# A change to a kernel

A Trainium2 kernel in raw Bass. Each change is traced through the code before it is run; then its result is given, and at the end why.

## The inputs

The reference program's inputs, by name, type and shape:

~~~text
x: float32 [2, 2048, 512]
ctx_2048: float32 [2, 154, 1024]
L0_attn_Wqkv: float32 [512, 1536]
L0_attn_bqkv: float32 [1536]
L0_attn_Wproj: float32 [512, 512]
L0_attn_bproj: float32 [512]
L0_attn_mapping: int32 [2048]
L0_xattn_Wq: float32 [512, 1024]
L0_xattn_Wkv: float32 [1024, 2048]
L0_xattn_null_kv: float32 [2, 64]
L0_xattn_Wout: float32 [1024, 512]
L0_xattn_ln_scale: float32 [512]
L0_xattn_ln_bias: float32 [512]
L0_ffn_Wr: float32 [512, 8]
L0_ffn_br: float32 [8]
L0_ffn_W1: float32 [8, 512, 512]
L0_ffn_b1: float32 [8, 512]
L0_ffn_W2: float32 [8, 512, 512]
L0_ffn_b2: float32 [8, 512]
~~~

## The kernel

This version passes the check below. Parts that the changes do not touch are left out, as marked.

~~~python
import concourse.bass as bass
from concourse import mybir
from concourse.alu_op_type import AluOpType as ALU
from contextlib import ExitStack
F32 = mybir.dt.float32
F32R = mybir.dt.float32r
I32 = mybir.dt.int32
ACT = mybir.ActivationFunctionType
AX = mybir.AxisListType
P = 128
B, M, D = 2, 2048, 512
T = B * M
NT = T // P
G = 4
NG = NT // G
KD = D // P
H1, D1, SEG, DIL, BLK = 16, 32, 128, 4, 64
NSEG = M // SEG
NKEY = SEG // DIL
# ... lines 20 to 26 left out
PW = 160
INNER = H2 * D2
KI = INNER // P
# ... lines 30 to 35 left out
def need(eng, sem, value):
    if not isinstance(value, int) or value > 0:
        eng.wait_ge(sem, value)
def hold(eng, sem, value):
    if not isinstance(value, int) or value > 0:
        eng.wait_ge(sem, value)
        eng.nop(nofuse=True)
# ... lines 43 to 47 left out
def decoder_kernel(nc, x, ctx, wqkv, bqkv, wproj, bproj, mapping, wq2, wkv2, null_kv, wout, ln_scale, ln_bias,
                   wr, br, w1, b1, w2, b2, out):
    x_rows = x.rearrange("b t d -> (b t) d")
    x_tiles = x_rows.rearrange("(n p) d -> p n d", p=P)
    out_rows = out.rearrange("b t d -> (b t) d")
    out_tiles = out_rows.rearrange("(n p) d -> p n d", p=P)
    x1_dram = nc.dram_tensor("x1_scratch", (T, D), F32, kind="Internal").ap()
    x1_tiles = x1_dram.rearrange("(n p) d -> p n d", p=P)
    slots_dram = nc.dram_tensor("slot_rows", (2 * T, ROW), F32, kind="Internal").ap()
    slot_tiles = slots_dram.rearrange("(n p) d -> p n d", p=P)
    with ExitStack() as keep:
        def sb(name, shape, dt=F32, stack=keep):
            return stack.enter_context(nc.sbuf_tensor(name, shape, dt))
        taken = []
        def sem(name):
            taken.append(nc.alloc_semaphore(name=name))
            return taken[-1]
        def release_sems():
# ... lines 66 to 72 stand in the diff
        head_mask = sb("head_mask", [P, 4])
        minus_half = sb("minus_half", [P, 4])
        rev = sb("rev", [P, E])
        token_int = sb("token_int", [P, NT], I32)
        token_f = sb("token_f", [P, NT])
# ... lines 78 to 85 left out
        stage_a = ExitStack()
        with stage_a:
            wq_h = sb("wq_h", [P, KD, D], F32R, stage_a)
            wq_l = sb("wq_l", [P, KD, D], F32R, stage_a)
            wp_h = sb("wp_h", [P, KD, D], F32R, stage_a)
            wp_l = sb("wp_l", [P, KD, D], F32R, stage_a)
            bproj_b = sb("bproj_b", [P, D], F32, stage_a)
            bq_col = sb("bq_col", [P, KD], F32, stage_a)
            k1 = sb("k1", [P, KD, B * NSEG, NKEY], F32, stage_a)
# ... lines 95 to 101 stand in the diff
                      null_kv, ln_scale, ln_bias, wr, br, slot_tiles, ident, upper, ones, head_mask, minus_half, rev,
                      token_int, token_f, bproj_b, lns_b, lnb_b, br_b, wr_sb, k2, v2_main, v2_rest,
# ... lines 104 to 110 stand in the diff
        with ExitStack() as st:
            cross_attention(nc, sem, lambda *a: sb(*a, stack=st), bank, x1_tiles, out_tiles, slots_dram, wq2, wout,
                            ident, upper, ones, minus_half, rev, token_int, token_f, lns_b, lnb_b, br_b, wr_sb, k2,
                            v2_main, v2_rest)
        keys_values.close()
        release_sems()
        with ExitStack() as st:
            experts(nc, sem, lambda *a: sb(*a, stack=st), bank, slot_tiles, out_rows, w1, b1, w2, b2, ident,
                    minus_half)
def setup(nc, sem, sb, bank, x_rows, ctx, wqkv, bqkv, wproj, bproj, mapping, wkv2, null_kv, ln_scale, ln_bias, wr, br,
          slot_tiles, ident, upper, ones, head_mask, minus_half, rev, token_int, token_f, bproj_b, lns_b, lnb_b, br_b,
          wr_sb, k2, v2_main, v2_rest, wq_h, wq_l, wp_h, wp_l, bq_col, k1, v1, idx_all, head_pick, head_spread,
# ... lines 123 to 136 left out
    v_tmp = sb("v_tmp", [P, 2, D])
    v_last = v_tmp[:, :, :].rearrange("p a d -> p (a d)")
# ... lines 139 to 150 left out
    maps_loaded, biases_loaded = sem("maps_loaded"), sem("biases_loaded")
    ctx_loaded = [sem("ctx_loaded0"), sem("ctx_loaded1"), sem("ctx_loaded_rest")]
    raw_loaded = [sem("raw_loaded0"), sem("raw_loaded1")]
    raw_high, raw_low = sem("raw_high"), sem("raw_low")
    keys_zeroed, spread_made = sem("keys_zeroed"), sem("spread_made")
    zeroed, masks, tables = sem("zeroed"), sem("masks"), sem("tables")
    ctx_zeroed, null_k_loaded, null_v_loaded = sem("ctx_zeroed"), sem("null_k_loaded"), sem("null_v_loaded")
    prefilled, empty_made, rest_placed = sem("prefilled"), sem("empty_made"), sem("rest_placed")
    turned, turned_high, turned_low = sem("turned"), sem("turned_high"), sem("turned_low")
    kv_done, block_done, kv_evac = sem("kv_done"), sem("block_done"), sem("kv_evac")
    xk_loaded, xk_stats, xk_aggr, xk_eps = sem("xk_loaded"), sem("xk_stats"), sem("xk_aggr"), sem("xk_eps")
    xk_rstd, xk_norm, v_done, v_biased = sem("xk_rstd"), sem("xk_norm"), sem("v_done"), sem("v_biased")
    v_copied, v_copied_act = sem("v_copied"), sem("v_copied_act")
# ... lines 164 to 174 left out
    CR = 3 * 2
# ... lines 176 to 178 left out
    with block as block:
        @block.sync
        def _(sp):
            def load(u):
                src, chunks, _, _ = units[u]
                need(sp, raw_low, u - 1)
                sp.dma_start(raw[:, u % 2, :].rearrange("p (k n) -> p k n", k=chunks),
                             src.rearrange("(k p) n -> p k n", p=P)).then_inc(raw_loaded[u % 2], 16)
# ... lines 187 to 192 left out
            with nc.allow_non_contiguous_dma(reason="small tables by column"):
                sp.dma_start(kmap[:, :], mapping.rearrange("(n p f) -> p n f", p=P, f=DIL)[:, :, 0])\
                    .then_inc(maps_loaded, 16)
                for b in range(B):
                    sp.dma_start(map_raw[:, b * 16:(b + 1) * 16],
                                 mapping.rearrange("(n p) -> p n", p=P)).then_inc(maps_loaded, 16)
                    sp.dma_start(seg_raw[0:1, b * 32:(b + 1) * 32],
                                 mapping.rearrange("(a n f) -> a n f", a=1, f=BLK)[:, :, 0]).then_inc(maps_loaded, 16)
            load(1)
            with nc.allow_non_contiguous_dma(reason="small biases by column"):
# ... lines 203 to 205 left out
                sp.dma_start(bproj_b[:, :], bproj.partition_broadcast(P)).then_inc(biases_loaded, 16)
# ... lines 207 to 229 left out
            sp.dma_start(slot_tiles[:, 0:NT, :],
                         empty_row[:, :].rearrange("p (a d) -> p a d", a=1).to_broadcast([P, NT, ROW]))\
# ... lines 232 to 235 left out
        def _(pool):
            pool.memset(ctx_sb[:, 2, :], 0.0).then_inc(ctx_zeroed, 1)
            pool.memset(ident[:, :], 0.0).then_inc(masks, 1)
            pool.memset(upper[:, :], 1.0).then_inc(masks, 1)
            pool.memset(head_mask[:, :], 1.0).then_inc(masks, 1)
            pool.memset(ones[:, :], 1.0).then_inc(masks, 1)
            pool.memset(minus_half[:, :], -0.5).then_inc(masks, 1)
            pool.wait_ge(masks, 5)
            pool.affine_select(out=ident[:, :], in_=ident[:, :], compare_op=ALU.not_equal, fill=1.0, base=0,
                               pattern=[[-1, P]], channel_multiplier=1).then_inc(masks, 1)
            pool.affine_select(out=upper[:, :], in_=upper[:, :], compare_op=ALU.is_ge, fill=0.0, base=0,
                               pattern=[[1, P]], channel_multiplier=-1).then_inc(masks, 1)
            pool.affine_select(out=head_mask[:, :], in_=head_mask[:, :], compare_op=ALU.is_ge, fill=0.0, base=0,
                               pattern=[[-32, 4]], channel_multiplier=1).then_inc(masks, 1)
            pool.wait_ge(masks, 8)
            pool.affine_select(out=head_mask[:, :], in_=head_mask[:, :], compare_op=ALU.is_ge, fill=0.0, base=31,
                               pattern=[[32, 4]], channel_multiplier=-1).then_inc(masks, 1)
            pool.iota(token_int[:, :], pattern=[[P, NT]], base=0, channel_multiplier=1).then_inc(masks, 1)
            pool.memset(v_tmp[:, 0, :], 0.0).then_inc(masks, 1)
# ... lines 255 to 261 stand in the diff
                pool.wait_ge(turned, CR + 4 * b)
                for n in range(4):
                    pool.indirect_dma_start(out=xk[:, n, :], out_offset=None, in_=x_rows,
                                            in_offset=bass.IndirectOffsetOnAxis(ap=kidx[:, b, n:n + 1], axis=0))\
                        .then_inc(xk_loaded, 16)
                pool.wait_ge(xk_eps, b + 1)
                pool.tensor_tensor(rstd[:, :], var_eps[:, :], minus_half[:, :], ALU.pow).then_inc(xk_rstd, 1)
        @block.scalar
        def _(act):
            def split(u):
# ... lines 272 to 274 left out
                act.activation(units[u][2], raw[:, u % 2, :].rearrange("p (k n) -> p k n", k=units[u][1]), ACT.Copy)\
                    .then_inc(raw_high, 1)
            def turn(r):
                act.wait_ge(turned, r + 1)
                if r < CR:
                    dst = ct_h[:, 4 * (r % 2):4 * (r % 2) + 4, (r // 2) * P:(r // 2 + 1) * P]
                else:
                    dst = xkt[(r - CR) // 4][0][:, :, ((r - CR) % 4) * P:((r - CR) % 4 + 1) * P]
                act.activation(dst, bank[r % 2][:, :].rearrange("p (k t) -> p k t", k=4), ACT.Copy)\
# ... lines 284 to 290 left out
            for n in range(NC):
                split(n + 1)
                for c in range(HB if n < KB else 3):
                    act.wait_ge(kv_done, m + 1)
                    src = bank[2 + m % 3]
# ... lines 296 to 306 left out
                    elif c < 2:
                        last = act.activation(v2_main[:, c, (n - KB) * CB:(n - KB + 1) * CB], src[:, 0:CB], ACT.Copy)
                    else:
                        act.wait_ge(spread_made, 1)
                        last = act.activation(v_last[0:64, (n - KB) * CB:(n - KB + 1) * CB], src[0:64, 0:CB], ACT.Copy)
# ... lines 312 to 317 left out
            for s in range(2):
                rows = slice(s * D2, (s + 1) * D2)
                act.activation(k2[rows, :, :, s, LC:L2],
                               null_k[rows, 0:1].rearrange("p (a b c) -> p a b c", a=1, b=1)
                               .to_broadcast([D2, B, KI, 1]), ACT.Copy, scale=SCALE2)
            split(NC + 1)
            act.wait_ge(biases_loaded, 16 * 8)
            for b in range(B):
                for c in range(KD):
                    act.wait_ge(kv_done, m + 1)
                    act.activation(k1[:, c, b * NSEG:b * NSEG + NSEG, :],
                                   bank[2 + m % 3][:, :].rearrange("p (s k) -> p s k", s=NSEG), ACT.Identity,
                                   bias=bk_col[:, c:c + 1]).then_inc(kv_evac, 1)
                    m += 1
                    if b == 0:
                        turn(CR + 4 + c)
                for n in range(4):
# ... lines 335 to 345 stand in the diff
                    split(NC + 3)
            act.wait_ge(null_v_loaded, 16 * 4 * B)
        @block.vector
        def _(dve):
# ... lines 350 to 353 left out
            def split(u):
                dve.wait_ge(raw_high, u + 1)
                dve.tensor_tensor(units[u][3], raw[:, u % 2, :].rearrange("p (k n) -> p k n", k=units[u][1]),
                                  units[u][2].bitcast(F32), ALU.subtract)\
                    .then_inc(raw_low, 1)
            def turn(r):
                dve.wait_ge(turned_high, r + 1)
                if r < CR:
                    cols = (slice(None), slice(4 * (r % 2), 4 * (r % 2) + 4), slice((r // 2) * P, (r // 2 + 1) * P))
                    high, low = ct_h[cols], ct_l[cols]
                else:
                    cols = (slice(None), slice(None), slice(((r - CR) % 4) * P, ((r - CR) % 4 + 1) * P))
                    high, low = (a[cols] for a in xkt[(r - CR) // 4])
                dve.tensor_tensor(low, bank[r % 2][:, :].rearrange("p (k t) -> p k t", k=4), high.bitcast(F32),
                                  ALU.subtract).then_inc(turned_low, 1)
            def norm(b):
# ... lines 370 to 380 left out
                for n in range(4):
                    dve.tensor_scalar(xk[:, n, :], xk[:, n, :], mv[:, n, 0:1], rstd[:, n:n + 1], ALU.subtract,
                                      ALU.mult).then_inc(xk_norm, 1)
# ... lines 384 to 402 left out
            dve.wait_ge(masks, 10)
            dve.tensor_copy(token_f[:, :], token_int[:, :])
            dve.tensor_copy(head_pick[:, :].rearrange("p (h d) -> p h d", h=4),
                            head_mask[:, :].rearrange("p (h d) -> p h d", d=1).to_broadcast([P, 4, 8]))
            dve.wait_ge(masks, 12)
            dve.tensor_copy(head_spread[:, :, :].rearrange("p c m -> p (c m)"), v_tmp[:, 0, :])\
# ... lines 409 to 422 left out
            for b in range(B):
                for n in range(4):
                    i = 4 * b + n
                    dve.wait_ge(v_done, i + 1)
                    need(dve, v_copied, i - 1)
                    need(dve, v_copied_act, i - 1)
                    dve.tensor_tensor(v_tmp[:, i % 2, :], bank[5 + i % 2][:, :], bv_b[:, :], ALU.add)\
# ... lines 430 to 440 stand in the diff
                    split(NC + 3)
        @block.tensor
        def _(pe):
            pe.wait_ge(masks, 9)
            def turn(r, src):
                need(pe, turned_low, r - 1)
                for k in range(4):
                    last = pe.transpose(bank[r % 2][:, k * P:(k + 1) * P], src(k), ident[:, :])
# ... lines 449 to 457 left out
            for n in range(NC):
                pe.wait_ge(raw_low, n + 1)
                for c in range(HB if n < KB else 3):
                    need(pe, kv_evac, m - 2)
                    for k in range(KC):
                        if n < KB:
                            w = [a[:, n % 2, k, c * P:(c + 1) * P] for a in (wc_h, wc_l)]
                            last = product(pe, bank[2 + m % 3][:, 0:CTX_COLS], w,
# ... lines 466 to 477 left out
            for b in range(B):
# ... lines 479 to 481 left out
                for c in range(KD):
                    need(pe, kv_evac, m - 2)
                    for k in range(KD):
                        w = [a[:, k, c * P:(c + 1) * P] for a in wkv_a[0]]
                        last = product(pe, bank[2 + m % 3][:, :], w, [a[:, k, :] for a in (xkt_h, xkt_l)], k == 0,
# ... lines 487 to 492 left out
                for n in range(4):
                    i = 4 * b + n
                    need(pe, v_biased, i - 1)
                    for k in range(KD):
                        t = [a[:, k, n * P:(n + 1) * P] for a in (xkt_h, xkt_l)]
# ... lines 498 to 516 stand in the diff
    at_l = sb("a_at_l", [P, 2, KD, P], F32R)
    xr = sb("a_xr", [P, G, D])
    stats = sb("a_stats", [P, G, 6])
    mv = sb("a_mv", [P, G, 2])
    var_eps = sb("a_var_eps", [P, G])
# ... lines 522 to 534 stand in the diff
        with eng.Fori(1, NG - 2) as i:
            step(i)
        for i in (NG - 2, NG - 1, NG):
            step(i)
    def there(i):
        return not isinstance(i, int) or 0 <= i < NG
    def tiled(n):
        return not isinstance(n, int) or 0 <= n < NT
# ... lines 543 to 545 left out
    with block as block:
        @block.sync
        def _(sp):
            def step(i):
                for t in range(G):
                    n = G * i + t
                    k = (t + 2) % G
                    if tiled(n - 2):
                        need(sp, s["x1_made"], n - 1)
                        sp.dma_start(x1_tiles[:, n - 2, :], xr[:, k, :]).then_inc(x1_stored[k], 16)
                    if tiled(n + 2):
                        need(sp, x1_stored[k], 16 * (i if t < 2 else i + 1))
                        sp.dma_start(xr[:, k, :], x_tiles[:, n + 2, :]).then_inc(xr_loaded[k], 16)
            step(-2)
            run(sp, step)
            for t in range(G):
# ... lines 562 to 586 stand in the diff
                    n = G * i + t
                    m, k = n + 7, (t + 3) % G
                    early = isinstance(n, int) and n < 0
                    if tiled(n + 1) and not early:
                        values(n + 1, t + 1)
                    if tiled(n + 2) and not early:
                        keys(n + 2, t)
                    if tiled(n):
                        hold(pool, xr_loaded[t], 16 * (i + 1))
                        pool.tensor_tensor(xr[:, t, :], xr[:, t, :], bproj_b[:, :], ALU.add)\
                            .then_inc(s["res_biased"], 1)
                    if there(i + 2):
                        hold(pool, s["x_turned"], G * (i + 1) + t + 1)
# ... lines 600 to 602 left out
            def gather(m, k):
                hold(pool, s["slot_tables"], m + 1)
                pool.indirect_dma_start(out=xg[:, k, :], out_offset=None, in_=x_rows,
                                        in_offset=bass.IndirectOffsetOnAxis(ap=idx[:, k:k + 1], axis=0))\
                    .then_inc(s[f"gathered{k}"], 16)
            def power(m, k):
                hold(pool, s["eps_done"], m + 1)
                pool.tensor_tensor(rstd[:, k:k + 1], var_eps[:, k:k + 1], minus_half[:, 0:1], ALU.pow)\
# ... lines 611 to 613 left out
            keys(0, 0)
            keys(1, 1)
            values(0, 0)
# ... lines 617 to 620 left out
        def _(act):
            def expo(n, t):
                need(act, s["s_shifted"], n + 1)
                act.activation(prob[:, t % G, :], prob[:, t % G, :], ACT.Exp, scale=SCALE1).then_inc(s["s_exp"], 1)
            def q_copy(i, c):
                need(act, s["q_done"], KD * i + c + 1)
                act.activation(qt[:, c, :], q_bank[c % 2][:, :], ACT.Identity, bias=bq_col[:, c:c + 1])\
# ... lines 628 to 643 stand in the diff
                        if t == 1:
                            xt_copy(i + 1, 2)
                        elif t > 1:
                            q_copy(i + 1, 2 * (t - 2))
                    if tiled(n):
                        need(act, s["recip_spread"], n + 1)
                        act.activation(recip_t[:, :], r_bank[:, :], ACT.Copy).then_inc(s["recip_evac"], 1)
                        need(act, s["a_norm"], n + 1)
                        act.activation(at_h[:, t % 2, :, :], mixed[:, :].rearrange("p (c t) -> p c t", c=KD),
                                       ACT.Copy).then_inc(s["a_high"], 1)
# ... lines 654 to 662 left out
        def _(dve):
            def table(m, k):
                dve.tensor_scalar(idx[:, k:k + 1], idx_all[:, bass.ds(m, 1)], 0, None, ALU.add)\
                    .then_inc(s["slot_tables"], 1)
            def row_stats(m, k, group):
                need(dve, s[f"gathered{k}"], 16 * (group + 1))
                dve.bn_stats(stats[:, k, :], xg[:, k, :]).then_inc(s["stats_done"], 1)
                hold(dve, s["stats_done"], m + 1)
                dve.bn_aggr(mv[:, k, :], stats[:, k, :]).then_inc(s["aggr_done"], 1)
                need(dve, s["aggr_done"], m + 1)
                dve.tensor_scalar(var_eps[:, k:k + 1], mv[:, k, 1:2], EPS1, None, ALU.add).then_inc(s["eps_done"], 1)
            def norm(m, k):
                need(dve, s["rstd_done"], m + 1)
# ... lines 676 to 691 stand in the diff
                for t in range(G):
                    n = G * i + t
                    m, k = n + 7, (t + 3) % G
                    if there(i + 2):
                        need(dve, s[f"gathered{t}"], 16 * (i + 2))
                        table(n + 8, t)
                    if tiled(n - 2):
                        need(dve, s["proj_done"], n - 1)
                        need(dve, s["res_biased"], n - 1)
                        r = (t + 2) % G
                        dve.tensor_tensor(xr[:, r, :], o_bank[:, :], xr[:, r, :], ALU.add).then_inc(s["x1_made"], 1)
                    if t == 0 and there(i + 1):
                        xt_copy(i + 1, 0)
                    if tiled(n):
                        need(dve, s["sum_done"], n + 1)
                        dve.tensor_scalar(total[:, :], sum_bank[:, 0:P], EPS_SUM, None, ALU.add)\
# ... lines 708 to 716 stand in the diff
                        xt_copy(i + 1, 2)
# ... lines 718 to 724 stand in the diff
                        need(dve, s["a_high"], n + 1)
                        dve.tensor_tensor(at_l[:, t % 2, :, :], mixed[:, :].rearrange("p (c t) -> p c t", c=KD),
                                          at_h[:, t % 2, :, :].bitcast(F32), ALU.subtract).then_inc(s["a_low"], 1)
                    if t < 2 and there(i + 1):
                        xt_copy(i + 1, 2 * t + 1)
# ... lines 730 to 737 left out
            for k in range(G):
                norm(k, k)
            run(dve, step)
        @block.tensor
# ... lines 742 to 785 stand in the diff
                need(pe, s["q_evac"], KD * i + c - 1)
                for k in range(KD):
                    last = product(pe, q_bank[c % 2][:, :], [a[:, k, c * P:(c + 1) * P] for a in (wq_h, wq_l)],
                                   [a[:, k, :] for a in (xt_h, xt_l)], k == 0, k == KD - 1)
                last.then_inc(s["q_done"], 1)
            def project(n, t, first, end):
                if first == 0:
                    need(pe, s["a_low"], n + 1)
                    need(pe, s["x1_made"], n)
                for c in range(first, end):
                    last = product(pe, o_bank[:, :], [a[:, t % 2, c, :] for a in (at_h, at_l)],
                                   [a[:, c, :] for a in (wp_h, wp_l)], c == 0, c == KD - 1)
                if end == KD:
                    last.then_inc(s["proj_done"], 1)
            def step(i):
                for t in range(G):
# ... lines 802 to 833 stand in the diff
    wq_h, wq_l = sb("b_wq_h", [P, KD, INNER], F32R), sb("b_wq_l", [P, KD, INNER], F32R)
    wo_h, wo_l = sb("b_wo_h", [P, KI, D], F32R), sb("b_wo_l", [P, KI, D], F32R)
    xn = sb("b_xn", [P, G, D])
    xt_h, xt_l = sb("b_xt_h", [P, KD, G * P], F32R), sb("b_xt_l", [P, KD, G * P], F32R)
    qt = sb("b_qt", [P, KI, G * P])
    prob = sb("b_prob", [P, 2, 4, PW, 4])
    raw = prob[:, :, :, :, :].rearrange("p a g k h -> p (a g k h)")[:, 0:2 * 2048].rearrange("p (a n) -> p a n", a=2)
# ... lines 841 to 847 left out
    neg_top, total, recip = sb("b_neg_top", [P, 2, H2]), sb("b_total", [P, 2, H2]), sb("b_recip", [P, 2, H2])
# ... lines 849 to 856 left out
    before = sb("b_before", [P, G + 1, E])
# ... lines 858 to 864 left out
    s = {n: sem("b_" + n) for n in names}
    raw_loaded = [sem("b_raw_loaded0"), sem("b_raw_loaded1")]
    x2_stored = [sem("b_x2_stored0"), sem("b_x2_stored1")]
    ln = {k: {n: sem(f"b_{k}_{n}") for n in ("stats", "aggr", "eps", "rstd")} for k in kinds}
    pt_bank, s_bank, q_bank, o_bank, w_bank, x_bank = bank[0:2], bank[2:4], bank[4], bank[5], bank[6], bank[7]
# ... lines 870 to 891 left out
    def tiled(n):
        return not isinstance(n, int) or 0 <= n < NT
# ... lines 894 to 896 left out
    with block as block:
        @block.sync
        def _(sp):
            def load_weights():
                for u, (src, _, _) in enumerate(units):
                    need(sp, s["raw_low"], u - 1)
                    sp.dma_start(raw[:, u % 2, :].rearrange("p (k n) -> p k n", k=4),
                                 src.rearrange("(k p) n -> p k n", p=P)).then_inc(raw_loaded[u % 2], 16)
            def step(i, *_):
                if isinstance(i, int) and i == -1:
                    load_weights()
                for t in range(G):
# ... lines 909 to 918 left out
                    if there(i + 2):
                        need(sp, s["x_turned"], G * (i + 1) + t + 1)
                        sp.dma_start(xn[:, t, :], x1_tiles[:, G * (i + 2) + t, :]).then_inc(s[f"x_loaded{t}"], 16)
                    if tiled(n):
                        need(sp, s["x2_made"], n)
                        sp.dma_start(xr[:, :], x1_tiles[:, n, :]).then_inc(s["xr_loaded"], 16)
# ... lines 925 to 928 left out
        def _(pool):
# ... lines 930 to 933 left out
            def step(i, *_):
                for t in range(G):
# ... lines 936 to 941 left out
                    if tiled(n - 1):
# ... lines 943 to 945 left out
                        pool.tensor_tensor(x2t, x2t, lns_b[:, :], ALU.mult).then_inc(s["w_scaled"], 1)
# ... lines 947 to 963 left out
        def _(act):
# ... lines 965 to 968 left out
            def expo(n, t, j):
# ... lines 970 to 975 left out
                last.then_inc(s["s_exp"], 1)
            def q_copy(i, c):
                need(act, s["q_done"], KI * i + c + 1)
                src = w_bank if isinstance(i, int) and i == 0 and c % 2 else q_bank
                act.activation(qt[:, c, :], src[:, :], ACT.Copy).then_inc(s["q_evac"], 1)
# ... lines 981 to 987 left out
            def xt_copy(i, k):
                need(act, s["x_turned"], G * i + k + 1)
                act.activation(xt_h[:, :, k * P:(k + 1) * P], x_bank[:, :].rearrange("p (k t) -> p k t", k=KD),
                               ACT.Copy).then_inc(s["x_high"], 1)
            def ot_copy(n, u):
                need(act, s["o_done"], 2 * n + u + 1)
                act.activation(ot_h[:, 4 * u:4 * u + 4, :], ot_bank[u][:, :].rearrange("p (c t) -> p c t", c=4),
                               ACT.Copy).then_inc(s["ot_high"], 1)
# ... lines 996 to 1027 left out
        def _(dve):
            dve.memset(before[:, :, :], 0.0)
            def split(u):
                dve.wait_ge(s["raw_high"], u + 1)
                dve.tensor_tensor(units[u][2], raw[:, u % 2, :].rearrange("p (k n) -> p k n", k=4),
                                  units[u][1].bitcast(F32), ALU.subtract).then_inc(s["raw_low"], 1)
            def norm_stats(kind, count, src, eps):
                dve.bn_stats(stats[kind][:, :], src).then_inc(ln[kind]["stats"], 1)
# ... lines 1036 to 1050 left out
            def xt_copy(i, k):
                need(dve, s["x_high"], G * i + k + 1)
                dve.tensor_tensor(xt_l[:, :, k * P:(k + 1) * P], x_bank[:, :].rearrange("p (k t) -> p k t", k=KD),
                                  xt_h[:, :, k * P:(k + 1) * P].bitcast(F32), ALU.subtract)\
                    .then_inc(s["x_low"], 1)
            def scale(n, t, g):
                need(dve, s["s_exp"], PS * n + 2 * g + 2)
                heads = recip[:, t % 2, 4 * g:4 * g + 4]
                dve.reciprocal(heads, total[:, t % 2, 4 * g:4 * g + 4]).then_inc(s["s_recip"], 1)
# ... lines 1060 to 1063 left out
            def ot_copy(n, u):
                need(dve, s["ot_high"], 2 * n + u + 1)
                dve.tensor_tensor(ot_l[:, 4 * u:4 * u + 4, :], ot_bank[u][:, :].rearrange("p (c t) -> p c t", c=4),
                                  ot_h[:, 4 * u:4 * u + 4, :].bitcast(F32), ALU.subtract).then_inc(s["ot_low"], 1)
# ... lines 1068 to 1092 left out
            def route_slots(i):
# ... lines 1094 to 1096 left out
                pos, keep, slot = c4["pos4"][:, :], c4["keep4"][:, :], c4["slot4"][:, :]
# ... lines 1098 to 1121 left out
            def step(i, *_):
                for t in range(G):
                    n = G * i + t
                    if isinstance(i, int) and i == -1:
                        if t == 2:
# ... lines 1127 to 1129 left out
                            dve.memset(prob[:, :, :, L2:PW, :], 0.0).then_inc(s["padded"], 1)
                    def top(j):
# ... lines 1132 to 1205 left out
        def _(pe):
            def turn_p(n, t, u):
# ... lines 1208 to 1212 left out
                for k in range(4):
                    src = prob[:, t % 2, k, P:PW, :].rearrange("p k h -> p (k h)") if u == 0 else \
# ... lines 1215 to 1217 left out
            def scores(n, t, b, j):
                need(pe, s["s_exp"], PS * n + j - 1)
                if t % G == 0:
                    need(pe, s["q_evac"], 2 * n + j + 1)
                pe.matmul(s_bank[j % 2][:, 0:2 * L2], qt[:, j, (t % G) * P:(t % G + 1) * P],
                          k2[:, b, j, :, :].rearrange("p h k -> p (h k)"), start=True, stop=True)\
                    .then_inc(s["s_done"], 1)
            def values(n, b, g):
                need(pe, s["pt_evac"], 3 * n + 1)
                evac, value = ((s["pt_evac_act"], 2 * n + 1), (s["pt_evac"], 3 * n + 2),
                               (s["pt_evac_act"], 2 * n + 2), (s["pt_evac"], 3 * n + 3))[g]
                need(pe, evac, value)
                for c in range(2):
                    o = (2 * (g % 2) + c) * P
                    pe.matmul(ot_bank[g // 2][:, o:o + P], v2_rest[:, b, g, c * P:(c + 1) * P], pt[:, g, :], start=True,
                              stop=False)
                    for h in range(2):
                        head = 4 * g + 2 * c + h
                        last = pe.matmul(ot_bank[g // 2][h * D2:(h + 1) * D2, o:o + P],
                                         v2_main[:, b, head * D2:(head + 1) * D2], pt[:, 4 + head, :], start=False,
                                         stop=True)
                if g % 2:
                    last.then_inc(s["o_done"], 1)
# ... lines 1241 to 1342 left out
def experts(nc, sem, sb, bank, slot_tiles, out_rows, w1, b1, w2, b2, ident, minus_half):
# ... lines 1344 to 1352 left out
    xt_h, xt_l = sb("c_xt_h", [P, KD, G * P], F32R), sb("c_xt_l", [P, KD, G * P], F32R)
# ... lines 1354 to 1361 left out
    s = {n: sem("c_" + n) for n in names}
    h_bank, x_bank, o_bank = bank[0:2], bank[2:4], bank[4:6]
# ... lines 1364 to 1375 left out
    with block as block:
        @block.sync
        def _(sp):
# ... lines 1379 to 1401 left out
        def _(pool):
            def prepare(e, par):
                hold(pool, s["eps_done"], e + 1)
                pool.tensor_tensor(rstd[:, :], var_eps[:, :], minus_half[:, :], ALU.pow).then_inc(s["rstd_done"], 1)
# ... lines 1406 to 1422 left out
        def _(act):
# ... lines 1424 to 1445 left out
            def work(e, par, more):
                hold(act, s[f"b_loaded{par}"], 32 * (times(e, par) + 1))
                for c in range(KD):
# ... lines 1449 to 1453 left out
                    act.activation(ht_h[:, c, :], h[:, c % 2, :], ACT.Copy).then_inc(s["h_high"], 1)
# ... lines 1455 to 1463 left out
        def _(dve):
# ... lines 1465 to 1475 left out
            def norm(e, par):
                need(dve, s["rstd_done"], e + 1)
                dve.tensor_tensor(gain[:, :], rstd[:, :], rows[:, par, :, D], ALU.mult).then_inc(s["gain_done"], 1)
                need(dve, s["gain_done"], e + 1)
                need(dve, s["x_turned"], G * e)
                for k in range(G):
                    dve.tensor_scalar(y[:, k, :], rows[:, par, k, 0:D], mv[:, k, 0:1], gain[:, k:k + 1],
                                      ALU.subtract, ALU.mult).then_inc(s["normed"], 1)
            def weights(e, par, m):
                need(dve, s["w_high"], 2 * e + m + 1)
                dve.tensor_tensor(w_l[:, par, m, :, :], raw[:, m, :].rearrange("p (k n) -> p k n", k=KD),
                                  w_h[:, par, m, :, :].bitcast(F32), ALU.subtract).then_inc(s["w_low"], 1)
# ... lines 1488 to 1493 left out
            def xt_copy(e, k):
                need(dve, s["x_high"], G * e + k + 1)
                dve.tensor_tensor(xt_l[:, :, k * P:(k + 1) * P],
                                  x_bank[k % 2][:, :].rearrange("p (k t) -> p k t", k=KD),
                                  xt_h[:, :, k * P:(k + 1) * P].bitcast(F32), ALU.subtract)\
                    .then_inc(s["x_low"], 1)
# ... lines 1500 to 1511 left out
            def finish(e, par, k):
# ... lines 1513 to 1516 left out
                dve.scalar_tensor_tensor(res[:, k, :], o_bank[k % 2][:, :], gate[:, par, k:k + 1],
                                         base[:, par, k, :], ALU.mult, ALU.add).then_inc(s["res_made"], 1)
# ... lines 1519 to 1540 left out
        def _(pe):
# ... lines 1542 to 1591 left out
~~~

## The check

Each version is built for the chip and then run in the instruction-level simulator with its race detector on. The run must end, and the outputs must be finite and agree with the reference within bounds. A version can fail by a data race, a semaphore race, a deadlock, NaN or inf, wrong values, a read of memory that it has not written, or a refusal by the build. The simulator fills memory that was never written with NaN and refuses most reads of bytes that still belong to an earlier tile.

## Change 1, to the kernel above

~~~diff
--- before.py
+++ after.py
@@ -66,7 +66,8 @@
             nc.clear_and_free_semaphores(taken)
             nc.all_engine_barrier()
             taken.clear()
-        bank = [keep.enter_context(nc.psum_tensor(f"bank{n}", [P, 512], F32)) for n in range(8)]
+        banks = keep.enter_context(nc.psum_tensor("bank", [P, 8, 512], F32))
+        bank = [banks[:, n, :] for n in range(8)]
         ident = sb("ident", [P, P])
         upper = sb("upper", [P, P])
         ones = sb("ones", [P, P])
@@ -95,7 +96,7 @@
             v1 = sb("v1", [P, B * NSEG, KD * D1], F32, stage_a)
             idx_all = sb("idx_all", [P, NT], I32, stage_a)
             head_pick = sb("head_pick", [P, 32], F32, stage_a)
-            head_spread = sb("head_spread", [P, KD, P], F32R, stage_a)
+            head_spread = sb("head_spread", [P, KD, P], F32, stage_a)
             seg_tab = sb("seg_tab", [1, T // BLK], I32, stage_a)
             with ExitStack() as st:
                 setup(nc, sem, lambda *a: sb(*a, stack=st), bank, x_rows, ctx, wqkv, bqkv, wproj, bproj, mapping, wkv2,
@@ -104,7 +105,7 @@
                       wq_h, wq_l, wp_h, wp_l, bq_col, k1, v1, idx_all, head_pick, head_spread, seg_tab)
             release_sems()
             with ExitStack() as st:
-                self_attention(nc, sem, lambda *a: sb(*a, stack=st), bank, x_rows, x_tiles, x1_tiles, ident, head_mask,
+                self_attention(nc, sem, lambda *a: sb(*a, stack=st), banks, x_rows, x_tiles, x1_tiles, ident, head_mask,
                                minus_half, bproj_b, wq_h, wq_l, wp_h, wp_l, bq_col, k1, v1, idx_all, head_pick,
                                head_spread, seg_tab)
         release_sems()
@@ -255,7 +256,7 @@
             pool.wait_ge(masks, 11)
             spread = v_tmp[:, 0, :].rearrange("p (c h d) -> p c h d", c=4, h=4)
             pool.affine_select(out=spread, in_=spread, compare_op=ALU.not_equal, fill=1.0, base=0,
-                               pattern=[[-32, 4], [-8, 4], [0, 32]], channel_multiplier=1).then_inc(masks, 1)
+                               pattern=[[-8, 4], [-32, 4], [0, 32]], channel_multiplier=1).then_inc(masks, 1)
             pool.memset(k2[:, :, :, :, :], 0.0).then_inc(keys_zeroed, 1)
             pool.wait_ge(tables, 1)
             for b in range(B):
@@ -335,11 +336,9 @@
                     i = 4 * b + n
                     act.wait_ge(v_biased, i + 1)
                     for s in range(4):
-                        for h in (2, 3):
-                            last = act.activation(
-                                v1[32 * h:32 * h + 32, b * NSEG + 4 * n + s, :].rearrange("p (c d) -> p c d", c=KD),
-                                v_tmp[32 * s:32 * s + 32, i % 2, :].rearrange("p (c h d) -> p c h d", c=KD, h=4)
-                                [:, :, h, :], ACT.Copy)
+                        for c in (2, 3):
+                            last = act.activation(v1[32 * c:32 * c + 32, b * NSEG + 4 * n + s, :],
+                                                  v_tmp[32 * s:32 * s + 32, i % 2, c * P:(c + 1) * P], ACT.Copy)
                     last.then_inc(v_copied_act, 1)
                 if b == 0:
                     split(NC + 2)
@@ -430,11 +429,9 @@
                         .then_inc(v_biased, 1)
                     dve.wait_ge(v_biased, i + 1)
                     for s in range(4):
-                        for h in (0, 1):
-                            last = dve.tensor_copy(
-                                v1[32 * h:32 * h + 32, b * NSEG + 4 * n + s, :].rearrange("p (c d) -> p c d", c=KD),
-                                v_tmp[32 * s:32 * s + 32, i % 2, :].rearrange("p (c h d) -> p c h d", c=KD, h=4)
-                                [:, :, h, :])
+                        for c in (0, 1):
+                            last = dve.tensor_copy(v1[32 * c:32 * c + 32, b * NSEG + 4 * n + s, :],
+                                                   v_tmp[32 * s:32 * s + 32, i % 2, c * P:(c + 1) * P])
                     last.then_inc(v_copied, 1)
                 if b == 0:
                     split(NC + 2)
@@ -498,19 +495,18 @@
                         last = product(pe, bank[5 + i % 2][:, :], t,
                                        [a[:, k, :] for a in wkv_a[1]], k == 0, k == KD - 1)
                     last.then_inc(v_done, 1)
-def self_attention(nc, sem, sb, bank, x_rows, x_tiles, x1_tiles, ident, head_mask, minus_half, bproj_b, wq_h, wq_l,
+def self_attention(nc, sem, sb, banks, x_rows, x_tiles, x1_tiles, ident, head_mask, minus_half, bproj_b, wq_h, wq_l,
                    wp_h, wp_l, bq_col, k1, v1, idx_all, head_pick, head_spread, seg_tab):
     idx = sb("a_idx", [P, G], I32)
     xg = sb("a_xg", [P, G, D])
     xt_h = sb("a_xt_h", [P, KD, G * P], F32R)
     xt_l = sb("a_xt_l", [P, KD, G * P], F32R)
     qt = sb("a_qt", [P, KD, G * P])
-    k_block = sb("a_k_block", [P, 4, KD, 4, NKEY])
-    v_block = sb("a_v_block", [P, 4, KD, 4, D1])
+    k_seg = sb("a_k_seg", [P, 4, KD, NKEY])
+    v_seg = sb("a_v_seg", [P, 4, KD * D1])
     prob = sb("a_prob", [P, G, D])
     top = sb("a_top", [P, G, 2 * KD])
     total, recip = sb("a_total", [P, P]), sb("a_recip", [P, P])
-    recip_h, recip_l = sb("a_recip_h", [P, P], F32R), sb("a_recip_l", [P, P], F32R)
     recip_t = sb("a_recip_t", [P, D])
     mixed = sb("a_mixed", [P, D])
     at_h = sb("a_at_h", [P, 2, KD, P], F32R)
@@ -522,13 +518,14 @@
     rstd = sb("a_rstd", [P, G])
     names = ("slot_tables gathered0 gathered1 gathered2 gathered3 stats_done aggr_done eps_done rstd_done normed "
              "x_turned x_high x_low q_done q_evac k_ready v_ready s_done s_top s_shifted s_exp a_done sum_done "
-             "sum_eps sum_recip recip_high recip_low recip_spread recip_evac a_norm a_high a_low proj_done x1_made "
+             "sum_eps sum_recip recip_spread recip_evac a_norm a_high a_low proj_done x1_made "
              "res_biased").split()
     s = {n: sem("a_" + n) for n in names}
     xr_loaded = [sem(f"a_xr_loaded{t}") for t in range(G)]
     x1_stored = [sem(f"a_x1_stored{t}") for t in range(G)]
-    x_bank, q_bank, s_bank, sum_bank, a_bank, o_bank, r_bank = (bank[0], bank[1:3], bank[3], bank[4], bank[5],
-                                                                bank[6], bank[7])
+    s_banks, a_banks = banks[:, 0:4, 0:P], banks[:, 0:4, P:2 * P]
+    sum_bank, r_bank, o_bank = banks[:, 4, :], banks[:, 4, :], banks[:, 5, :]
+    x_bank, q_bank = ([banks[:, 6, :], banks[:, 7, :]] for _ in range(2))
     def run(eng, step):
         for i in (-1, 0):
             step(i)
@@ -562,25 +559,20 @@
                 sp.wait_ge(x1_stored[t], 16 * NG)
         @block.gpsimd
         def _(pool):
-            def spread(dst, src):
-                return pool.tensor_tensor(dst, src, head_mask[:, :].rearrange("p (a h d) -> p a h d", a=1, d=1)
-                                          .to_broadcast([P, KD, 4, 32]), ALU.mult)
             def segment(n, j):
                 return pool.value_load(seg_tab[0:1, bass.ds(2 * n + j, 1)], min_val=0, max_val=B * NSEG - 1)
             def values(n, t):
                 hold(pool, s["a_done"], n - 1)
                 for j in range(2):
                     g = segment(n, j)
-                    ins = spread(v_block[:, 2 * (t % 2) + j, :, :, :],
-                                 v1[:, bass.ds(g, 1), :].rearrange("p a (c d) -> p c a d", c=KD)
-                                 .to_broadcast([P, KD, 4, D1]))
+                    ins = pool.tensor_copy(v_seg[:, 2 * (t % 2) + j:2 * (t % 2) + j + 1, :], v1[:, bass.ds(g, 1), :])
                 ins.then_inc(s["v_ready"], 1)
             def keys(n, t):
                 hold(pool, s["s_done"], n - 1)
                 for j in range(2):
                     g = segment(n, j)
-                    ins = spread(k_block[:, 2 * (t % 2) + j, :, :, :],
-                                 k1[:, :, bass.ds(g, 1), :].to_broadcast([P, KD, 4, NKEY]))
+                    ins = pool.tensor_copy(k_seg[:, 2 * (t % 2) + j, :, :].rearrange("p c (a k) -> p c a k", a=1),
+                                           k1[:, :, bass.ds(g, 1), :])
                 ins.then_inc(s["k_ready"], 1)
             def step(i):
                 for t in range(G):
@@ -628,16 +620,13 @@
                     .then_inc(s["q_evac"], 1)
             def xt_copy(i, k):
                 need(act, s["x_turned"], G * i + k + 1)
-                act.activation(xt_h[:, :, k * P:(k + 1) * P], x_bank[:, :].rearrange("p (k t) -> p k t", k=KD),
+                act.activation(xt_h[:, :, k * P:(k + 1) * P], x_bank[k % 2][:, :].rearrange("p (k t) -> p k t", k=KD),
                                ACT.Copy).then_inc(s["x_high"], 1)
             def step(i):
                 for t in range(G):
                     n = G * i + t
                     if t == 0 and there(i + 1):
                         xt_copy(i + 1, 0)
-                    if tiled(n):
-                        need(act, s["sum_recip"], n + 1)
-                        act.activation(recip_h[:, :], recip[:, :], ACT.Copy).then_inc(s["recip_high"], 1)
                     if t < 3 and tiled(n + 1):
                         expo(n + 1, t + 1)
                     if there(i + 1):
@@ -676,16 +665,17 @@
                 dve.tensor_scalar(xg[:, k, :], xg[:, k, :], mv[:, k, 0:1], rstd[:, k:k + 1], ALU.subtract,
                                   ALU.mult).then_inc(s["normed"], 1)
             def shift(n, t):
-                s3 = s_bank[:, :].rearrange("p (c q) -> p c q", q=BLK)
+                s3 = s_banks.rearrange("p h (j q) -> p h j q", q=BLK)
                 need(dve, s["s_done"], n + 1)
-                dve.tensor_reduce(top[:, t % G, :], s3, AX.X, ALU.max).then_inc(s["s_top"], 1)
+                dve.tensor_reduce(top[:, t % G, :].rearrange("p (h j) -> p h j", j=2), s3, AX.X, ALU.max).then_inc(s["s_top"], 1)
                 need(dve, s["s_top"], n + 1)
-                dve.tensor_tensor(prob[:, t % G, :].rearrange("p (c q) -> p c q", q=BLK), s3,
-                                  top[:, t % G, :].rearrange("p (c q) -> p c q", q=1)
-                                  .to_broadcast([P, 2 * KD, BLK]), ALU.subtract).then_inc(s["s_shifted"], 1)
+                dve.tensor_tensor(prob[:, t % G, :].rearrange("p (h j q) -> p h j q", j=2, q=BLK), s3,
+                                  top[:, t % G, :].rearrange("p (h j q) -> p h j q", j=2, q=1)
+                                  .to_broadcast([P, 4, 2, BLK]), ALU.subtract).then_inc(s["s_shifted"], 1)
             def xt_copy(i, k):
                 need(dve, s["x_high"], G * i + k + 1)
-                dve.tensor_tensor(xt_l[:, :, k * P:(k + 1) * P], x_bank[:, :].rearrange("p (k t) -> p k t", k=KD),
+                dve.tensor_tensor(xt_l[:, :, k * P:(k + 1) * P],
+                                  x_bank[k % 2][:, :].rearrange("p (k t) -> p k t", k=KD),
                                   xt_h[:, :, k * P:(k + 1) * P].bitcast(F32), ALU.subtract)\
                     .then_inc(s["x_low"], 1)
             def step(i):
@@ -708,9 +698,6 @@
                             .then_inc(s["sum_eps"], 1)
                         need(dve, s["sum_eps"], n + 1)
                         dve.reciprocal(recip[:, :], total[:, :]).then_inc(s["sum_recip"], 1)
-                        need(dve, s["recip_high"], n + 1)
-                        dve.tensor_tensor(recip_l[:, :], recip[:, :], recip_h[:, :].bitcast(F32), ALU.subtract)\
-                            .then_inc(s["recip_low"], 1)
                     if t < 3 and tiled(n + 1):
                         shift(n + 1, t + 1)
                     if t == 1 and there(i + 1):
@@ -718,7 +705,9 @@
                     if tiled(n):
                         need(dve, s["a_done"], n + 1)
                         need(dve, s["recip_evac"], n + 1)
-                        dve.tensor_tensor(mixed[:, :], a_bank[:, :], recip_t[:, :], ALU.mult).then_inc(s["a_norm"], 1)
+                        dve.tensor_tensor(mixed[:, :].rearrange("p (c t) -> p c t", c=KD), a_banks,
+                                          recip_t[:, :].rearrange("p (c t) -> p c t", c=KD), ALU.mult)\
+                            .then_inc(s["a_norm"], 1)
                     if normed_in(i, t):
                         row_stats(m, k, i + 2 if t else i + 1)
                     if tiled(n):
@@ -742,44 +731,48 @@
         def _(pe):
             def sums(n, t):
                 need(pe, s["s_exp"], n + 1)
-                need(pe, s["sum_eps"], n)
-                for c in range(KD):
-                    last = pe.matmul(sum_bank[32 * c:32 * c + 32, 0:P], head_pick[:, :],
-                                     prob[:, t, c * P:(c + 1) * P], start=True, stop=True)
+                need(pe, s["recip_evac"], n)
+                for h in range(4):
+                    last = pe.matmul(sum_bank[32 * h:32 * h + 32, 0:P], head_pick[:, :],
+                                     prob[:, t, h * P:(h + 1) * P], start=True, stop=True)
                 last.then_inc(s["sum_done"], 1)
-            def scores(n, t):
-                need(pe, s["k_ready"], n + 1)
-                need(pe, s["s_shifted"], n)
-                for c in range(KD):
-                    for j in range(2):
-                        o = c * P + BLK * j
-                        last = pe.matmul(s_bank[:, o:o + BLK], k_block[:, 2 * (t % 2) + j, c, :, :],
-                                         qt[:, c, (t % G) * P + BLK * j:(t % G) * P + BLK * (j + 1)], start=True,
-                                         stop=True)
+            def scores(n, t, after):
+                hold(pe, s["k_ready"], n + 1)
+                hold(pe, s["a_norm"], after)
+                for j in range(2):
+                    for c in range(KD):
+                        for h in range(4):
+                            heads, keys = slice(32 * h, 32 * h + 32), slice(32 * c, 32 * c + 32)
+                            last = pe.matmul(s_banks[keys, h, BLK * j:BLK * (j + 1)],
+                                             k_seg[heads, 2 * (t % 2) + j, c, :],
+                                             qt[heads, c, (t % G) * P + BLK * j:(t % G) * P + BLK * (j + 1)],
+                                             start=True, stop=True)
                 last.then_inc(s["s_done"], 1)
-            def values(n, t):
-                need(pe, s["v_ready"], n + 1)
-                need(pe, s["a_norm"], n)
-                for c in range(KD):
-                    for j in range(2):
-                        o = c * P + BLK * j
-                        last = pe.matmul(a_bank[:, o:o + BLK], v_block[:, 2 * (t % 2) + j, c, :, :],
-                                         prob[:, t, o:o + BLK], start=True, stop=True)
+            def values(n, t, after):
+                hold(pe, s["v_ready"], n + 1)
+                hold(pe, s["s_exp"], n + 1)
+                hold(pe, s["s_shifted"], after)
+                for j in range(2):
+                    for h in range(4):
+                        for c in range(KD):
+                            heads, keys = slice(32 * h, 32 * h + 32), slice(32 * c, 32 * c + 32)
+                            o = h * P + BLK * j
+                            last = pe.matmul(a_banks[heads, c, BLK * j:BLK * (j + 1)],
+                                             v_seg[keys, 2 * (t % 2) + j, heads], prob[keys, t, o:o + BLK],
+                                             start=True, stop=True)
                 last.then_inc(s["a_done"], 1)
             def turn_x(i, k):
                 need(pe, s["normed"], G * i + k + 1)
-                need(pe, s["x_low"], G * i + k)
+                need(pe, s["x_low"], G * i + k - 1)
+                need(pe, s["q_evac"], KD * i)
                 for c in range(KD):
-                    last = pe.transpose(x_bank[:, c * P:(c + 1) * P], xg[:, k, c * P:(c + 1) * P], ident[:, :])
+                    last = pe.transpose(x_bank[k % 2][:, c * P:(c + 1) * P], xg[:, k, c * P:(c + 1) * P], ident[:, :])
                 last.then_inc(s["x_turned"], 1)
             def spread_recip(n):
-                need(pe, s["recip_low"], n + 1)
-                need(pe, s["recip_evac"], n)
+                need(pe, s["sum_recip"], n + 1)
                 for c in range(KD):
-                    pe.matmul(r_bank[:, c * P:(c + 1) * P], head_spread[:, c, :], recip_h[:, :], start=True,
-                              stop=False)
-                    last = pe.matmul(r_bank[:, c * P:(c + 1) * P], head_spread[:, c, :], recip_l[:, :],
-                                     start=False, stop=True)
+                    last = pe.matmul(r_bank[:, c * P:(c + 1) * P], head_spread[:, c, :], recip[:, :], start=True,
+                                     stop=True)
                 last.then_inc(s["recip_spread"], 1)
             def queries(i, c):
                 need(pe, s["x_low"], G * (i + 1))
@@ -802,32 +795,32 @@
                     n = G * i + t
                     if t == 0 and there(i + 1):
                         turn_x(i + 1, 0)
+                    if t < 3 and tiled(n + 1):
+                        scores(n + 1, t + 1, n)
                     if tiled(n):
                         sums(n, t)
-                    if t < 3 and tiled(n + 1):
-                        scores(n + 1, t + 1)
-                    if tiled(n):
-                        values(n, t)
                     if there(i + 1):
                         if t == 1:
                             turn_x(i + 1, 2)
                         elif t > 1:
                             queries(i + 1, 2 * (t - 2))
+                    if tiled(n - 1):
+                        project(n - 1, t + 1, 0, 1)
                     if tiled(n):
                         spread_recip(n)
                     if t == 3 and there(i + 1):
                         queries(i + 1, 3)
-                    if tiled(n - 1):
-                        project(n - 1, t + 1, 0, 1)
-                    if t == 3 and tiled(n + 1):
-                        need(pe, s["q_evac"], KD * (i + 2))
-                        scores(n + 1, t + 1)
+                    if tiled(n):
+                        values(n, t, n + 1 if t == 3 else n + 2)
                     if tiled(n - 1):
                         project(n - 1, t + 1, 1, KD)
                     if t == 2 and there(i + 1):
                         queries(i + 1, 1)
                     if t < 2 and there(i + 1):
                         turn_x(i + 1, 2 * t + 1)
+                    if t == 3 and tiled(n + 1):
+                        need(pe, s["q_evac"], KD * (i + 2))
+                        scores(n + 1, 0, n + 1)
             run(pe, step)
 def cross_attention(nc, sem, sb, bank, x1_tiles, out_tiles, slots_dram, wq2, wout, ident, upper, ones, minus_half, rev,
                     token_int, token_f, lns_b, lnb_b, br_b, wr_sb, k2, v2_main, v2_rest):
~~~

### Trace

1. The hunks in order.
 - Eight PSUM tensors become one `banks` [P, 8, 512], with `bank` as views of it.
 - `head_spread` becomes F32.
 - `self_attention` receives `banks`.
 - The spread pattern becomes `[-8,4],[-32,4]`.
 - `v1` copies (ACT c=2,3; DVE c=0,1) change to partitions 32c, columns 32h+d.
 - `k_block`/`v_block` become `k_seg`/`v_seg`; `recip_h`/`recip_l` and semaphores `recip_high`/`recip_low` go.
 - Bank map: `s_banks` is columns 0:128 of banks 0-3, `a_banks` columns 128:256 of the same banks. Bank 4 holds sums and `r_bank`, bank 5 `o_bank`, banks 6-7 both `x_bank` and `q_bank`.
 - Pool uses `tensor_copy` instead of the masked spread.
 - ACT and DVE lose the recip split; `shift` and `a_norm` take 4-D views.
 - PE: `sums`, `scores`, `values`, `turn_x` and `spread_recip` get new waits, and the step order changes, with `scores` ahead of `sums`.

2. Layout. `v1[32c+key, seg, 32h+d]` comes from `v_tmp[32s+key, c*128+32h+d]`, head index split as (c, h). `k_seg[32h+d, j, c, key]` contracts over 32 partitions with `qt[heads, c, ...]` into `s_banks[32c+key, h, q]`. `prob[32c+key, t, 128h+q]` contracts with `v_seg[keys, ..., heads]` into `a_banks[32h+d, c, q]`. This equals the layout of `mixed` by c, so the algebra holds.

3. Normaliser. `head_pick` sums each 32-partition group c into 8 rows, so `sum_bank[32h+8c+x]` holds the total of (h, c). `head_spread[p, c, 32h+d]` is 1 at p = 8c+32h, which the new pattern gives. `token` operands are F32 on both sides of `spread_recip`, so dropping the high/low pair is consistent. `head_spread` is written by `dve.tensor_copy(head_spread...)` in setup.

4. Operand rules. Row starts 32h and column starts 32c are each among 0/32/64/96. Are two row tiles writing one bank? In `scores` bank h is only written by row tile h; in `values` bank c only by row tile c. Bank b therefore always pairs with row tile b, which meets the row-tile warning that the Trainium skill's PSUM page gives. DVE multiplies one PSUM input by one SBUF input. `start=True, stop=True` everywhere here, so no partial sum can be cleared.

5. Bank 4. `sums(n)` waits `recip_evac` n, so ACT has read the former `r_bank`. `spread_recip(n)` waits `sum_recip` n+1, which follows DVE's read of `sum_bank`. Closed. `recip` is rewritten only after `sum_done` n+2, which PE increments behind `spread_recip(n)`; the TensorE page says matmuls complete in program order.

6. Banks 6-7. `turn_x(i,k)` waits `x_low` G*i+k-1, so the tile two earlier in the same bank is read out, and `q_evac` KD*i covers the prior queries. `queries(i,c)` waits `x_low` G*(i+1). Both sharings are ordered.

7. Banks 0-3 under the new waits. `values(n)` waits `s_shifted` n+2 for t<3 and n+1 for t=3. `scores(n+1, ..., after=n)` waits `k_ready` n+2 and `a_norm` n. The old `scores(n)` waited `need(pe, s["s_shifted"], n)`; that line is gone. What now keeps scores of tile n+1 off the columns that `shift(n)` still reads?
 - t=1, n=1: `scores(2)` comes after `values(0, 0, 2)`, held on `s_shifted` 2, so `shift(1)` is over. Ordered.
 - t=2, n=2: `values(1)` held `s_shifted` 3. Ordered.
 - t=3, n=3: `scores(4, 0, 4)` comes after `values(3, 3, 4)`, held on `s_shifted` 4; `shift(3)` is over. `a_norm` 4 covers `a_banks`. Ordered.
 - t=0, n=4: `scores(5, 1, 4)`. The last `values` was `values(3)` at `s_shifted` 4, which does not cover `shift(4)` (value 5). `a_norm` 4 does not either.

8. Could a PE instruction between `scores(4)` and `scores(5)` supply the order? Only `turn_x(2, 0)` lies there: `normed` 9, `x_low` 7, `q_evac` 8. `q_evac` 8 was already required before `scores(4)` by `need(pe, s["q_evac"], KD * (i + 2))`; `x_low` 7 precedes those queries too. `sums(4)`, whose `s_exp` 5 would imply `shift(4)`, now sits after `scores(5)`.

9. `normed` 9 is tile 8. `row_stats(m, k, ...)` uses m = n+7, so tile 8 is handled at n=1, t=1 of step 0. The call to `norm` in the DVE step is left out, as is the t=3 call of `shift`; by the indices the former belongs around t=1 of step 0 and `shift(4)` at the end of t=3, since `scores(4)` is issued only at the end of PE's t=3. DVE completing `norm` early gives no order with a later `shift`.

10. Does `k_ready` 6 supply it? `keys(5)` holds `s_done` 4, which is scores of tile 3. It does not depend on `shift(4)`.

11. First trip. Step -1, t=3: `scores(0, 0, 0)`. Step 0, t=0: `turn_x(1, 0)` on `normed` 5, `x_low` 3, `q_evac` 4, then `scores(1, 1, 0)`: `k_ready` 2 comes from the Pool prologue `keys(1, 1)`, and `hold(pe, s["a_norm"], 0)` issues no wait. So `scores(1)` can write `banks[:, 0:4, 0:128]` right behind `scores(0)`, while `shift(0)` makes two DVE passes (max, then subtract) after `s_done` 1. The same bytes, and the same bank and quadrant, are written by PE and read by DVE with no order.

12. Deadlock: PE t=0 order is scores, sums, `spread_recip`, values; DVE does total, reciprocal, `shift(1)`, then `a_norm`, and ACT evacuates recip after `expo(1)`. `values(0)` on `s_shifted` 2 needs only `scores(1)`, already issued. No cycle in the printed lines.

13. `qt`: `queries(i+1, 0)` at t=2 stands behind `scores(4i+3)`, so `q_copy` on `q_done` overwrites only read data. `prob` slots return after four tiles, behind `values` of the old tile. Both close.

14. Ranking. The one fault found is at the group boundary: scores of the group's second tile over the first tile's unread scores, met on the first trip and every group after. It surfaces as an unordered PE write against a DVE read, ahead of any wrong value. The remaining uncertainty is the hidden placement of `norm` and of the t=3 `shift`. The forecast is a data race.

Verdict before the run: it fails with a data race (chance of passing: 8 in 100).

### Result

The version failed with a data race.

~~~text
PsumBankConflict: PSUM bank conflict (core 0): DVE READ(bank) and the earlier PE WRITE(bank) both use PSUM bank 0, partitions 0-31, and nothing orders them: the earlier instruction is PE instruction #829 and engine DVE is only synchronized with PE instructions through #824.
Prior Instruction I-3821 :  PE Matmult out=[dt.float32@bank_set:[[4096, 32], [1, 64]]] in=[dt.float32@a_qt_set+128:[[2048, 32], [1, 64]], dt.float32@a_k_seg_set+256:[[512, 32], [1, 32]]] start_tensor_calc=True stop_tensor_calc=True tile_size=(32, 32) tile_position=(0, 0) 
Current Instruction I-3258 : DVE TensorReduce wait:S[a_s_done]>=1 out=[dt.float32@a_top_set:[[32, 128], [1, 8]]] in=[dt.float32@bank_set:[[4096, 128], [512, 4], [64, 2], [1, 64]]] op=AluOpType.max axis=AxisListType.X  update:S[a_s_top]++1
~~~

## Trying a fix

Steps 7 and 11 found this. DVE's reduce, waiting `a_s_done` >= 1, is `shift(0)`. PE #829 reads `a_qt_set+128` and `a_k_seg_set+256` (t=1, j=0), so it is `scores(1)`. The repair can restore the dropped `s_shifted` n wait in `scores`, covering every group boundary.

~~~diff
--- before.py
+++ after.py
@@ -739,4 +739,5 @@
             def scores(n, t, after):
                 hold(pe, s["k_ready"], n + 1)
+                hold(pe, s["s_shifted"], n)
                 hold(pe, s["a_norm"], after)
                 for j in range(2):
~~~

`scores(1)` now waits for `s_shifted` 1 and `scores(5)` for 5, so both DVE passes of the preceding `shift` have left banks 0-3. In the middle of a group, `shift(n)` needs `sums(n-1)`, which PE has already issued before `scores(n+1)`, so no cycle appears. The hidden t=3 `shift` likely needs only earlier PE work. The remaining risk is a second fault hidden by this early one, in the bank 4 or 6-7 sharing or in left-out lines. Chance of passing: 85 in 100.

The patched version passed the check.

The pass confirms that the race is gone and that the added wait brings no deadlock; the patched version was not run on a chip. It cures the fault. By the printed waits the line adds order only at a group's second tile, since `values` covers the others, so the overlap it gives up is the racing one. Moving `sums` back ahead of `scores` would be another place to mend; no run tried it alone.

## Why change 1 failed

The original had two guards here: `need(pe, s["s_shifted"], n)` in `scores`, and `sums` ahead of it, whose `s_exp` wait comes after the shift. The change took away both.

The deciding rule comes from the message, which wants bank accesses ordered, and from the Trainium skill's PSUM page: a TensorE write with a VectorE read in one bank and quadrant at the same time raises `PSUM_COLLISION`. A chip would be harmed if the two overlap in time, and unread scores could also be overwritten. Not run.

The trace in hindsight. Step 11 decided it; steps 7, 8 and 10 had shown the same gap at `scores(5)`. Step 12 is false in "needs only `scores(1)`": on DVE `shift(1)` stands behind the total, which waits `sum_done` 1, so `sums(0)` is needed too; it is issued ahead of `values(0)`, so the printed lines still show no cycle. Step 3's "`token` operands" names the wrong thing: `spread_recip` takes `head_spread` and `recip`. Step 1 is wrong that `a_norm` takes 4-D views: only `shift` does, while the `a_norm` multiply takes the 3-D `a_banks` and `p c t` views of `mixed` and `recip_t`; nothing later rests on it. Step 9 rests on left-out lines for `norm` and the last `shift`. The first result settles the doubt in step 14 about a race on the first trip but does not reach the later group boundaries; the patched version passed with the wait in place at those too, and no second fault showed.

To carry over. When a change drops a wait and also moves a neighbouring instruction whose wait implied the same order, trace the waits that remain for every tile position in the loop group and for the first trip, since they may cover every position but one.
